# A change to a kernel

A Trainium2 kernel in raw Bass. Each change is traced through the code before it is run; then its result is given, and at the end why.

## The inputs

From the reference program:

~~~python
kernel_name = 'mk_recurrent_d1_jaxref_r4_a17ca3'
~~~

The reference program's inputs, by name, type and shape:

~~~text
L0_attn_x: float32 [4, 1024, 256]
L0_attn_Wq: float32 [256, 256]
L0_attn_Wk: float32 [256, 128]
L0_attn_Wv: float32 [256, 128]
L0_attn_Wo: float32 [256, 256]
L0_attn_lambda_q1: float32 [8]
L0_attn_lambda_k1: float32 [8]
L0_attn_lambda_q2: float32 [8]
L0_attn_lambda_k2: float32 [8]
L0_attn_rms_w: float32 [16]
L0_ffn_router_W: float32 [2, 256, 6]
L0_ffn_router_b: float32 [2, 6]
L0_ffn_gate_bias: float32 [2, 6]
L0_ffn_exp_Wup: float32 [6, 256, 256]
L0_ffn_exp_bup: float32 [6, 256]
L0_ffn_exp_Wg: float32 [6, 256, 256]
L0_ffn_exp_bg: float32 [6, 256]
L0_ffn_exp_Wdown: float32 [6, 256, 256]
L0_ffn_exp_bdown: float32 [6, 256]
L0_ffn_share_Wup: float32 [256, 512]
L0_ffn_share_bup: float32 [512]
L0_ffn_share_Wg: float32 [256, 256]
L0_ffn_share_bg: float32 [256]
L0_ffn_share_Wdown: float32 [256, 256]
L0_ffn_share_bdown: float32 [256]
L0_ffn_norm_w: float32 [2, 256]
~~~

## The kernel

This version passes the check below. Parts that the changes do not touch are left out, as marked.

~~~python
from contextlib import ExitStack
import math
import numpy as np
import concourse.bass as bass
from concourse import mybir
F32 = mybir.dt.float32
F32R = mybir.dt.float32r
BF16 = mybir.dt.bfloat16
U32 = mybir.dt.uint32
I32 = mybir.dt.int32
ALU = mybir.AluOpType
ACT = mybir.ActivationFunctionType
AX = mybir.AxisListType.X
P = 128
B, T, E = 4, 1024, 256
N = B * T
KT = E // P
C = 512
TB = C // P
NCH = N // C
NQ, NK, KVH, HD = 32, 16, 8, 8
VD = 2 * HD
MAPS = NQ // KVH
UNITS = B * KVH
NEXP, NSH, LAYERS = 6, 2, 2
# ... lines 26 to 29 left out
NEG = -1e30
SQ_MAX = 2.0 ** 64
PARTS = 3
PROWS = PARTS * PARTS * HD
SROWS = PROWS + PARTS
# ... lines 35 to 40 stand in the diff
assert len(MAXJ) == JOBS
SRING = 3
LEAD = 43
# ... lines 44 to 49 left out
XROW = E + 16
PAD_BLOCKS, PAD_STEP = 80, 10
assert NBLK <= PAD_BLOCKS and LAYERS * PAD_BLOCKS == PAD_STEP * (UNITS // 2)
NB = N // P
REGS = 8
SEND_FROM, SEND_EVERY = 18, 8
class Steps:
    def __init__(self, eng, sem):
        self.eng, self.sem, self.base, self.n = eng, sem, 0, 0
    def done(self, ins):
        self.n += 1
        ins.then_inc(self.sem, 1)
    def wait(self):
        self.eng.wait_ge(self.sem, self.base + self.n)
    def enter(self, turn, per):
        self.start = self.base + self.n
        self.base, self.n, self.per = self.start + turn * per, 0, per
    def leave(self, turns):
        assert self.n == self.per, (self.n, self.per)
        self.base, self.n = self.start + turns * self.per, 0
def build(nc, t, out):
    with ExitStack() as ctx:
        def sb(name, shape, dt=F32):
            return ctx.enter_context(nc.sbuf_tensor(name, shape, dt))
        def sem(name):
            return ctx.enter_context(nc.semaphore(name))
# ... lines 76 to 89 left out
        wv = sb("wv", [P, KT, P])
        wo = sb("wo", [P, KT, E])
        ident = sb("ident", [P, P])
        identb = sb("identb", [P, P], BF16)
        maskq = sb("maskq", [P, P], BF16)
        maskk = sb("maskk", [P, P], BF16)
        before = sb("before", [P, P], BF16)
        onesb = sb("onesb", [P, P], BF16)
        small = sb("small", [P, 512])
        rbuf = sb("rbuf", [P, 6400], F32R)
        gbuf = sb("gbuf", [P, 2 * TB * 2 * E + 4 * XROW])
        xw = sb("xw", [P, NB, XROW])
        fbuf = sb("fbuf", [P, 5632])
        rt = sb("rt", [P, 1216])
        selh = sb("selh", [P, NB, NEXP], BF16)
        slots = sb("slots", [P, 2, NB], U32)
        bidx = sb("bidx", [P, 4], U32)
        etab = sb("etab", [1, 72], I32)
        rw = sb("rw", [P, KT, LAYERS, NEXP])
        def carve(buf, sizes):
            views, at = [], 0
            for shape in sizes:
                n = int(np.prod(shape))
                v = buf[:, at:at + n]
                at += n
                names = "abcd"[:len(shape)]
                if len(shape) > 1:
                    v = v.rearrange(f"p ({' '.join(names)}) -> p {' '.join(names)}",
                                    **dict(zip(names, shape)))
                views.append(v)
            assert at <= buf.shape[1], (at, buf.shape)
            return views
# ... lines 122 to 132 stand in the diff
        qst1, kst1, qst0, kst0 = carve(rbuf[:, 0:6144].bitcast(BF16), [(2, MAPS, C), (2, T), (2, MAPS, C), (2, T)])
        qst, kst = (qst0, qst1), (kst0, kst1)
        probs, otsb, ot_e, attn_st, vu2 = carve(fbuf, [(PRING, C), (C,), (16, VD), (2, TB, 2 * VD), (512,)])
        vu = vu2.rearrange("p (a k d) -> p a k d", a=2, k=8)
# ... lines 137 to 140 left out
        gate, sel, runA, runB, gab, wab, ejf, tot, cum, base, hi32 = carve(rt, [
            (NB, NEXP), (NB, NEXP), (16 + NB, NEXP), (16 + NB, NEXP), (2, NB), (2, NB), (NBLK,),
            (NEXP,), (NEXP,), (NEXP,), (NB,)])
        run2 = rt[:, 2 * NB * NEXP:2 * NB * NEXP + 2 * (16 + NB) * NEXP]
        biased, cmp, r1, r2 = carve(runB.rearrange("p n e -> p (n e)"),
                                    [(TB, NEXP), (TB, NEXP, NEXP), (TB, NEXP), (TB, NEXP)])
        tmp = runB[:, 16:16 + NB]
        slot = runA[:, 16:16 + NB]
        xh, xl, bxh, bxl, brow, selb = carve(rbuf, [
            (2, KT, C), (2, KT, C), (2, KT, P), (2, KT, P), (3 * E,), (4, P)])
        yl, xg = carve(gbuf, [(2, TB, 2 * E), (4, XROW)])
        (xf, uacc, ub, uT, sq, nwb) = carve(fbuf, [(KT, C), (2, KT, C), (2, E), (2, E), (TB, E), (LAYERS, E)])
        su = carve(wqk, [(2, C)])[0]
        bsu = su[:, :, 0:E]
        bout = carve(wstage[:, :, :].rearrange("p a n -> p (a n)"), [(4, E)])[0]
        wupT = uacc
        braw, bdsb, bhi = fbuf[0:2 * NEXP, 0:3 * E], fbuf[0:2 * NEXP, 3 * E:4 * E], fbuf[0:2 * NEXP, 3072:3072 + 3 * E]
# ... lines 158 to 160 left out
        rsum, rarg, rfin, rexp = (wv[:, :, :].rearrange("p k n -> p (k n)")[:, 64 * i:64 * (i + 1)] for i in range(4))
        ain = rbuf[:, 0:2048].rearrange("p (a k n) -> p a k n", a=2, k=TB)
        xsum = rbuf[:, 2048:4096].rearrange("p (a k n) -> p a k n", a=2, k=TB)
        stash = wstage[:, :, :].rearrange("p a (k n) -> p a k n", k=2)
        aT = xf
        gT = ro
# ... lines 167 to 172 stand in the diff
        wproj_ready = sem("wproj_ready")
        dve_consts = sem("dve_consts")
        act_consts = sem("act_consts")
        dve_step = sem("dve_step")
        pool_step = sem("pool_step")
        wstage_in = [sem(f"wstage_in{s}") for s in range(2)]
# ... lines 179 to 185 stand in the diff
            sem("a_roped"), sem("a_high"), sem("a_rest"), sem("a_mid"), sem("a_split"), sem("a_vst"))
        a_qk_out = [sem(f"a_qk_out{h}") for h in range(2)]
        a_v_out = [sem(f"a_v_out{h}") for h in range(2)]
        b_zero = [sem(f"b_zero{p}") for p in range(2)]
# ... lines 190 to 192 left out
        b_scores, b_exp, b_pv = sem("b_scores"), sem("b_exp"), sem("b_pv")
# ... lines 194 to 221 left out
            sem("n_clamped"), sem("n_sq"), sem("n_arg"), sem("n_pow"), sem("n_out"))
        n_stored = [sem(f"n_stored{p}") for p in range(2)]
        d_ain, d_xin, d_out = ([sem(f"{n}{h}") for h in range(2)] for n in ("d_ain", "d_xin", "d_out"))
# ... lines 225 to 231 stand in the diff
        def set_ones(eng, par):
# ... lines 233 to 254 stand in the diff
            with nc.allow_non_contiguous_dma("small bias tables, router weights"):
                for k in range(KT):
                    load(bup[:, 0:NEXP, k], t["L0_ffn_exp_bup"][:, k * P:(k + 1) * P].rearrange("e p -> p e"))
                load(bup[:, NEXP:NE, :].rearrange("p e k -> p (e k)"),
# ... lines 259 to 266 stand in the diff
            load(tri, t["tri"].partition_broadcast(P))
            load(thr, t["thr"].partition_broadcast(P))
            load(enum, t["enum"].partition_broadcast(P))
            load(enine, t["enine"].partition_broadcast(P))
            load(jnum, t["jnum"].partition_broadcast(P))
            load(row_e, t["row_e"])
            load(row_hi[0:2 * NEXP], t["row_hi"])
            load(row_lo[0:2 * NEXP], t["row_lo"])
            assert n == N_CONSTS, n
            def stores(c, h):
                b, t0 = c // 2, C * h
                for a in range(2):
                    sp.wait_ge(a_split, 3 * c + a + 1)
                    for part in range(PARTS):
                        d = q_scr[part].rearrange("(d a) (b g) m t -> a d b (g m) t", a=2, b=B)
                        sp.dma_start(d[a, :, b, :, t0:t0 + C], q3[:, h, a, part]).then_inc(a_qk_out[h], 16)
                sp.wait_ge(a_split, 3 * (c + 1))
                for part in range(PARTS):
                    d = k_scr[:, part].rearrange("d (b g) s t -> d b (g s) t", b=B)
# ... lines 286 to 293 stand in the diff
                                     q_scr[:, :, u, :, ts].rearrange("a d m t -> (a d) m t")
                                     ).then_inc(b_qk_in[par][h], 16)
                        sp.dma_start(kst[par][PARTS * HD * r:PARTS * HD * (r + 1), :, ts],
                                     k_scr[:, :, u, :, ts].rearrange("d a s t -> (d a) s t")
                                     ).then_inc(b_qk_in[par][h], 16)
            def load_v(u, par):
                sp.dma_start(vu[:, par, :, 0:VD], v_scr[:, u].rearrange("(k p) d -> p k d", p=P)
# ... lines 301 to 306 left out
            sp.wait_ge(b_zero[0], 1)
            sp.wait_ge(consts_ready, 7)
            load_qk(0, 0)
# ... lines 310 to 316 left out
            sp.wait_ge(b_zero[1], 1)
# ... lines 318 to 322 left out
            def store_attn(u, h):
                sp.wait_ge(b_attn, 2 * u + h + 1)
                sp.dma_start(a_scr[h, :, :, u],
# ... lines 326 to 334 stand in the diff
                store_shift(u, par, 1)
                if not first:
# ... lines 337 to 354 left out
            sp.wait_ge(b_exp, JOBS * UNITS)
            sp.wait_ge(b_pv, JOBS * UNITS)
            sp.wait_ge(b_maxs, JOBS * UNITS)
# ... lines 358 to 416 left out
            for c in range(NCH):
                sp.wait_ge(x_sent[c], 16 * 2 * TB * LAYERS)
# ... lines 419 to 440 left out
            for c in range(NCH):
# ... lines 442 to 447 left out
                sp.dma_start(ov[c], xw[:, TB * c:TB * (c + 1), 0:E]).then_inc(d_out[c % 2], 16)
# ... lines 449 to 453 left out
        def _(pool):
            st = Steps(pool, pool_step)
            st.done(pool.memset(ident[:, :], 0.0))
            st.wait()
            pool.affine_select(out=ident[:, :], in_=ident[:, :], pattern=[[-1, P]], compare_op=ALU.not_equal,
                               fill=1.0, base=0, channel_multiplier=1).then_inc(ident_ready, 1)
            pool.wait_ge(wraw_in, 32)
            for k in range(KT):
# ... lines 462 to 465 left out
                raw = wstage[:, 1, k * P:(k + 1) * P].rearrange("p (h a d) -> p a d h", a=2, d=4)
                for s in range(2):
# ... lines 468 to 497 stand in the diff
            up += [t["L0_ffn_share_Wup"][:, E * s:E * (s + 1)] for s in range(NSH)]
            gate_w = [t["L0_ffn_exp_Wg"][e] for e in range(NEXP)] + [t["L0_ffn_share_Wg"]] * NSH
            down_w = [t["L0_ffn_exp_Wdown"][e] for e in range(NEXP)] + [t["L0_ffn_share_Wdown"]]
            pool.wait_ge(wproj_ready, 12)
            pool.wait_ge(a_split, 3 * NCH)
# ... lines 503 to 506 left out
            for e in range(NE):
# ... lines 508 to 516 left out
                pool.tensor_tensor(WZL[:, :, e, 0:E], raw[0], WZH[:, :, e, 0:E].bitcast(F32), ALU.subtract
# ... lines 518 to 522 left out
            def send_x(j):
                pool.wait_ge(r_slots, j + 1)
                for blk in range(NB):
                    for a in range(2):
                        if j == 0:
                            pool.wait_ge(b_exp, JOBS * SEND_FROM + SEND_EVERY * (2 * blk + a))
                        pool.indirect_dma_start(
                            xs_scr, bass.IndirectOffsetOnAxis(ap=slots[:, a, blk:blk + 1], axis=0), xw[:, blk, 0:E + 16], None
# ... lines 531 to 538 left out
            def norm_power(c, piece):
# ... lines 540 to 542 left out
                pool.tensor_tensor(rarg[:, cols], rarg[:, cols], epow, ALU.pow).then_inc(n_pow, 1)
            def inv_rms(n):
# ... lines 545 to 549 left out
                st.done(pool.tensor_scalar(ssq[:, n % 2], ssq[:, n % 2], 1.0 / E, 1e-6, ALU.mult, ALU.add))
                st.wait()
                pool.tensor_tensor(rsx[:, n % 2], ssq[:, n % 2], epow[:, 0:TB], ALU.pow).then_inc(m_rs, 1)
# ... lines 553 to 565 left out
            def finish(c):
                pool.wait_ge(d_sg, c + 1)
                pool.wait_ge(d_xin[c % 2], 16 * (c // 2 + 1))
                pool.tensor_tensor(xw[:, TB * c:TB * (c + 1), 0:E], gT[:, c % 2].rearrange("p (k n) -> p k n", k=TB),
                                   xres[c % 2].rearrange("p (k n) -> p k n", k=TB), ALU.add).then_inc(d_fin, 1)
# ... lines 571 to 576 left out
        def _(pe):
            def turn_x(c, h):
                pe.wait_ge(a_normed, TB * (c + 1))
                if not (isinstance(c, int) and c == 0):
                    pe.wait_ge(a_xt, KT * c)
                for m in range(KT):
                    for k in range(TB):
                        last = pe.transpose(ps[:, m, k * P:(k + 1) * P], xw[:, TB * c + k, m * P:(m + 1) * P], ident[:, :])
                last.then_inc(a_transposed, 1)
# ... lines 586 to 599 stand in the diff
                                         start=(k == 0), stop=(k == KT - 1))
                last.then_inc(a_proj_k, 1)
                if not first:
                    pe.wait_ge(a_vst, c)
                for tb in range(TB):
                    for k in range(KT):
                        last = pe.matmul(ps[:, 6, tb * P:(tb + 1) * P], xst[:, h, k, tb * P:(tb + 1) * P], wv[:, k],
# ... lines 607 to 610 left out
                for tb in range(TB):
                    for k in range(KT):
                        last = pe.matmul(ps[:, TR, 8 * tb:8 * tb + NEXP], xst[:, h, k, tb * P:(tb + 1) * P], rw[:, k, 0],
                                         start=(k == 0), stop=(k == KT - 1))
                last.then_inc(r_logits, 1)
# ... lines 616 to 622 stand in the diff
            turn_x(2, 0)
            for b in range(1, B - 1):
                project(2 * b, 0)
                turn_x(2 * b + 1, 1)
                project(2 * b + 1, 1)
                turn_x(2 * b + 2, 0)
            project(NCH - 2, 0)
            turn_x(NCH - 1, 1)
# ... lines 631 to 637 stand in the diff
            def max_matmul(u, par, s, first=False):
                i, piece, m = MAXJ[s]
                if s == 0:
# ... lines 641 to 643 left out
                if not (first and s < SRING):
                    pe.wait_ge(b_maxed, JOBS * u + s + 1 - SRING)
# ... lines 646 to 651 left out
                if diag:
                    ins = pe.matmul(o[:, width - P:width], identb[:, :], maskq[:, :], start=False, stop=True)
                ins.then_inc(b_maxs, 1)
            def scores(u, par, s, first):
                (h, j), m = GROUPS[s // MAPS], s % MAPS
                if s in (0, MAPS * 4):
                    pe.wait_ge(b_shift_in[par][h], 48 * (u // 2 + 1))
                if not (first and s < SRING):
                    pe.wait_ge(b_exp, JOBS * u + s + 1 - SRING)
                t0 = max(0, P * j - C * h)
                o = ps[:, ST + s % SRING, t0:C]
                diag = P * j >= C * h
                ins = pe.matmul(o, kst[par][0:SROWS, m % 2, P * j:P * (j + 1)], qst[par][0:SROWS, h, m, t0:C],
                                start=True, stop=not diag)
                if diag:
                    ins = pe.matmul(o[:, 0:P], identb[:, :], maskk[:, :], start=False, stop=True)
                ins.then_inc(b_scores, 1)
            def values(u, par, s, first):
                (h, j), m = GROUPS[s // MAPS], s % MAPS
                if s == 0:
                    pe.wait_ge(b_v_in[par], 16 * (u // 2 + 1))
                if s in (0, MAPS * 4) and not (first and s == 0):
                    pe.wait_ge(b_ot_out, 2 * u + h)
                pe.wait_ge(b_exp, JOBS * u + s + 1)
# ... lines 676 to 678 left out
            def turn_shift(u, h):
                if h == 0:
                    pe.wait_ge(b_maxed, JOBS * u + MAXA)
# ... lines 682 to 740 left out
            pe.wait_ge(b_exp, JOBS * UNITS)
            pe.wait_ge(b_maxed, JOBS * UNITS)
# ... lines 743 to 959 left out
        @block.scalar
        def _(act):
# ... lines 962 to 968 stand in the diff
                    act.wait_ge(r_logits, c - 1)
                for m in range(KT):
                    act.copy(xst[:, h, m], ps[:, m]).then_inc(a_xt, 1)
# ... lines 972 to 976 left out
            def part_of(h, tile, part):
                return q3[:, h, tile, part] if tile < 2 else k3[:, h, part]
            def high_part(c, h, tile):
                act.wait_ge(a_roped, 3 * c + tile + 1)
                if tile == 0 and c >= 2:
                    act.wait_ge(a_qk_out[h], 144 * (c // 2))
                act.copy(part_of(h, tile, 0), roped[tile]).then_inc(a_high, 1)
            def mid_part(c, h, tile):
                act.wait_ge(a_rest, 3 * c + tile + 1)
                act.copy(part_of(h, tile, 1), roped[tile]).then_inc(a_mid, 1)
            def a_step(c, h, ahead=2):
                if ahead > 1:
                    act.dma_start(xin[:, h], x_v[h, c // 2 + 1]).then_inc(a_xin[h], 16)
# ... lines 990 to 1009 stand in the diff
                a_step(2 * b + 1, 1)
            a_step(NCH - 2, 0, 1)
            a_step(NCH - 1, 1, 0)
            act.wait_ge(a_split, 3 * NCH)
            act.wait_ge(a_transposed, NCH)
            def ot_evacuate(u, h):
                act.wait_ge(b_pv, JOBS * u + (16 if h == 0 else JOBS))
# ... lines 1017 to 1019 left out
            def unit(u, par, first, last=False):
                for s in range(JOBS):
                    if first and s == ROUTE_AT[5]:
                        route_exp(0)
                    (h, j), m = GROUPS[s // MAPS], s % MAPS
                    act.wait_ge(b_scores, JOBS * u + s + 1)
                    if m == 0 and not (first and s < PRING):
                        act.wait_ge(b_pv, JOBS * u + s - MAPS)
                    t0 = max(0, P * j - C * h)
                    act.activation(probs[:, s % PRING, t0:C], ps[:, s % SRING, t0:C], ACT.Exp, scale=SCALE
# ... lines 1030 to 1160 left out
        def _(dve):
            st = Steps(dve, dve_step)
            def go(ins):
                st.done(ins)
                st.wait()
            def make_consts():
                dve.wait_ge(consts_in, 16 * N_CONSTS)
                st.done(dve.memset(bupm, 0.0))
                st.done(dve.memset(etab[:, :], 0))
                for i in range(2):
                    st.done(dve.tensor_tensor(lamp[:, i], lamv[:, 2 * i], lamv[:, 2 * i + 1], ALU.mult))
                st.done(dve.tensor_scalar(rmsw, rmsw, 1.0 - LAMBDA_INIT, None, ALU.mult))
                st.wait()
                st.done(dve.tensor_reduce(lams, lamp, AX, ALU.add))
                st.wait()
                for k in range(KT):
                    for half in range(2):
                        at = 12 * k + NEXP * half
                        dve.tensor_copy(bupm.rearrange("p (e n) -> p e n", n=25)[:, :, at:at + 1], bup[:, 0:NEXP, k:k + 1]
                                        ).then_inc(f_bupm, 1)
                dve.tensor_scalar(wo[:, :, :].rearrange("p k n -> p (k n)"), wo[:, :, :].rearrange("p k n -> p (k n)"),
                                  rmsw, None, ALU.mult).then_inc(dve_consts, 1)
# ... lines 1183 to 1237 stand in the diff
                dve.tensor_tensor(g, ps[:, TR, 0:8 * TB].rearrange("p (n e) -> p n e", e=8)[:, :, 0:NEXP],
                                  rb[:, j].unsqueeze(1).broadcast_to((P, TB, NEXP)), ALU.add).then_inc(r_gate, 1)
                dve.wait_ge(r_gate, NCH * j + c + 1)
                go(dve.tensor_tensor(biased, g, gb[:, j].unsqueeze(1).broadcast_to((P, TB, NEXP)), ALU.add))
                go(dve.tensor_tensor(cmp, biased.unsqueeze(2).broadcast_to((P, TB, NEXP, NEXP)),
                                     biased.unsqueeze(3).broadcast_to((P, TB, NEXP, NEXP)), ALU.is_gt))
                go(dve.tensor_tensor(cmp, cmp, upper.unsqueeze(1).broadcast_to((P, TB, NEXP, NEXP)), ALU.mult))
                st.done(dve.tensor_reduce(r1, cmp, AX, ALU.add))
                go(dve.tensor_reduce(r2, cmp.rearrange("p n e j -> p n j e"), AX, ALU.add))
                go(dve.tensor_tensor(r1, r1, r2, ALU.subtract))
                st.done(dve.tensor_tensor(sel[:, TB * c:TB * (c + 1)], r1,
                                          thr.unsqueeze(1).broadcast_to((P, TB, NEXP)), ALU.is_lt))
            def blocks(v):
                return v.unsqueeze(1).broadcast_to((P, NB, NEXP))
            def experts(v):
                return v.unsqueeze(2).broadcast_to((P, NB, NEXP))
            def chosen(j):
                st.wait()
                st.done(dve.memset(runA[:, 0:16], 0.0))
                st.done(dve.memset(runB[:, 0:16], 0.0))
                dve.tensor_copy(selh[:, :, :], sel).then_inc(r_sel, 1)
            def route(j, part):
                counts = ps[:, TR, NB * NEXP:2 * NB * NEXP].rearrange("p (n e) -> p n e", e=NEXP)
                low = xw[:, :, E + 1]
                if part == 0:
                    dve.wait_ge(r_ranked, j + 1)
                    go(dve.tensor_copy(runA[:, 16:], counts))
                    for a, b, by in ((runA, runB, 1), (runB, runA, 2), (runA, runB, 4), (runB, runA, 8)):
                        go(dve.tensor_tensor(b[:, 16:], a[:, 16:], a[:, 16 - by:16 + NB - by], ALU.add))
                elif part == 1:
                    go(dve.tensor_tensor(runB[:, 16:], runA[:, 16:], runA[:, 0:NB], ALU.add))
                    go(dve.tensor_scalar(tot, runB[:, 15 + NB], 1.0 / P, 0.5 - 0.5 / P, ALU.mult, ALU.add))
                    go(dve.tensor_scalar(tot, tot, 2.0 ** 23, None, ALU.add))
                    go(dve.tensor_scalar(tot, tot, 2.0 ** 23, None, ALU.subtract))
                    st.done(dve.tensor_tensor(slot, runB[:, 16:], counts, ALU.subtract))
# ... lines 1273 to 1276 left out
                elif part == 2:
# ... lines 1278 to 1285 left out
                    go(dve.tensor_tensor(slot, slot, blocks(base), ALU.add))
                    go(dve.tensor_tensor(tmp, sel, blocks(enum), ALU.mult))
                    go(dve.tensor_reduce(hi32, tmp, AX, ALU.max))
                elif part in (3, 4):
# ... lines 1290 to 1292 left out
                    go(dve.tensor_tensor(tmp, tmp, slot, ALU.mult))
                    go(dve.tensor_reduce(gab[:, a], tmp, AX, ALU.add))
                    last = dve.tensor_copy(slots[:, a], gab[:, a])
                    if a == 0:
                        st.done(last)
# ... lines 1298 to 1300 left out
                    st.wait()
                    go(dve.tensor_tensor(tmp, blocks(enum), experts(mine), ALU.is_equal))
                    go(dve.tensor_tensor(tmp, tmp, gate, ALU.mult))
                    go(dve.tensor_reduce(gab[:, a], tmp, AX, ALU.add))
                elif part == 5:
                    peak = tmp[:, 0:6, :].rearrange("p n e -> p (n e)")[:, 0:NB]
                    go(dve.tensor_tensor(peak, gab[:, 0], gab[:, 1], ALU.max))
                    dve.tensor_tensor(gab, gab, peak.unsqueeze(1).broadcast_to((P, 2, NB)), ALU.subtract
# ... lines 1309 to 1311 left out
                    go(dve.tensor_tensor(each, jnum.unsqueeze(2).broadcast_to((P, NBLK, NEXP - 1)),
                                         cum[:, 0:NEXP - 1].unsqueeze(1).broadcast_to((P, NBLK, NEXP - 1)), ALU.is_ge))
                    go(dve.tensor_reduce(ejf, each, AX, ALU.add))
                    dve.tensor_scalar(etab[:, 0:NBLK], ejf[0:1], 512.0, None, ALU.mult).then_inc(r_table, 1)
                else:
                    total = hi32
                    dve.wait_ge(r_exp, j + 1)
# ... lines 1319 to 1333 stand in the diff
                dve.wait_ge(b_maxs, JOBS * u + s + 1)
                n = 4 * m + i % 4
                dve.tensor_reduce(mx[:, i // 4, piece, n:n + 1], ps[:, SRING + s % SRING, 0:width], AX, ALU.max,
                                  negate=True).then_inc(b_maxed, 1)
            def shift_full(u):
                dve.wait_ge(b_maxed, JOBS * (u + 1))
                dve.tensor_tensor(mx[:, 1, 0], mx[:, 1, 0], mx[:, 1, 1], ALU.min).then_inc(b_mfull, 1)
            def shift_rows(u, h, par, first):
# ... lines 1342 to 1344 left out
                full, rest = ps[0:16, TR, 0:P], mrest[:, h]
                go(dve.tensor_copy(mrows[:, h, 0], full))
                go(dve.tensor_tensor(rest, full, mrows[:, h, 0], ALU.subtract))
                go(dve.tensor_copy(mrows[:, h, 1], rest))
                dve.tensor_tensor(mrows[:, h, 2], rest, mrows[:, h, 1], ALU.subtract).then_inc(b_mrows, 1)
            def combine(u, h, first):
                dve.wait_ge(b_ot_turned, 2 * u + h + 1)
                v = ps[:, TR, :].rearrange("p (n d) -> p n d", d=32)
                go(dve.reciprocal(rec[:, :], v[:, :, VD]))
                r2v = rec[:, :].rearrange("p (n c) -> p n c", c=2)[:, :, 1]
                go(dve.tensor_scalar(r2v, r2v, lamneg, None, ALU.mult))
                dve.tensor_tensor(ot_e, v[:, :, 0:VD], rec[:, :].unsqueeze(2).broadcast_to((P, 16, VD)), ALU.mult
# ... lines 1357 to 1362 left out
                dve.tensor_tensor(attn_st[:, h].rearrange("p k (r d) -> p (k r) d", r=2), ev[:, :, 0], ev[:, :, 1],
                                  ALU.add).then_inc(b_attn, 1)
            def unit(u, par, first, last):
                for s in range(JOBS):
                    w = s + LEAD
                    if w < JOBS:
# ... lines 1369 to 1400 left out
            def fold_low(e):
                dve.wait_ge(f_high, e + 1)
                dve.tensor_tensor(WZL[:, :, e, E:2 * E], ps[:, e % 2].rearrange("p (k n) -> p k n", k=KT),
                                  WZH[:, :, e, E:2 * E].bitcast(F32), ALU.subtract).then_inc(f_low, 1)
# ... lines 1405 to 1417 left out
            for e in range(NE):
                fold_low(e)
                if e == NEXP:
                    dve.wait_ge(f_prod, e + 1)
                    dve.tensor_tensor(bzs.rearrange("p s k -> p k s"), ps[:, 4, 0:NSH * KT].rearrange("p (k s) -> p k s", k=KT),
                                      bgs.unsqueeze(2).broadcast_to((P, KT, NSH)), ALU.add).then_inc(f_share, 1)
# ... lines 1424 to 1429 left out
            def rows_gated(turn):
# ... lines 1431 to 1433 left out
                dve.tensor_tensor(ub[:, turn % 2], bsu[:, turn % 2], ps[:, turn % 2, 0:E], ALU.mult).then_inc(e_u, 1)
# ... lines 1435 to 1440 left out
            def rows_index(j, q):
# ... lines 1442 to 1446 left out
                dve.scalar_tensor_tensor(bidx[:, turn % 4:turn % 4 + 1], meta[:, E + 1:E + 2], ejf[:, q:q + 1],
                                         meta[:, E:E + 1], ALU.is_lt, ALU.add).then_inc(e_idx, 1)
            def norm(c, part):
# ... lines 1450 to 1459 left out
                else:
                    dve.wait_ge(n_pow, 4 * (c + 1))
                    st.wait()
# ... lines 1463 to 1465 left out
                    dve.tensor_tensor(ro[:, c % 2].rearrange("p (n d) -> p n d", d=VD),
                                      ra[:, c % 2].rearrange("p (n d) -> p n d", d=VD),
                                      rarg.unsqueeze(2).broadcast_to((P, TB * E // VD, VD)), ALU.mult).then_inc(n_out, 1)
# ... lines 1469 to 1489 left out
            def gated(n, i):
# ... lines 1491 to 1494 left out
                if s == 0:
# ... lines 1496 to 1499 left out
                    dve.scalar_tensor_tensor(uacc[:, n % 2, m], h, b, su[:, m], ALU.add, ALU.mult).then_inc(s_u, 1)
                else:
                    go(dve.scalar_tensor_tensor(su[:, m], h, b, su[:, m], ALU.add, ALU.mult))
                    dve.wait_ge(s_u, 4 * n + m + 1)
                    dve.tensor_tensor(uacc[:, n % 2, m], uacc[:, n % 2, m], su[:, m], ALU.add).then_inc(s_u, 1)
# ... lines 1505 to 1516 left out
            def combine(n):
# ... lines 1518 to 1520 left out
                for a in range(2):
                    for k in range(TB):
                        row = xw[:, TB * c + k, 0:E]
                        into = row if n < NCH or a == 1 else xsum[:, n % 2, k].bitcast(F32)
                        ins = dve.scalar_tensor_tensor(row, yl[:, n % 2, k, E * a:E * (a + 1)],
# ... lines 1526 to 1530 left out
                    if a == 0:
                        st.wait()
# ... lines 1533 to 1566 left out
            def weigh(c):
# ... lines 1568 to 1570 left out
                dve.tensor_tensor(gT[:, c % 2].rearrange("p (k n) -> p k n", k=TB), xw[:, TB * c:TB * (c + 1), 0:E],
                                  nwb[:, 1].unsqueeze(1).broadcast_to((P, TB, E)), ALU.mult).then_inc(d_nw, 1)
            def apply(c):
# ... lines 1574 to 1577 left out
                dve.tensor_tensor(gT[:, par], gT[:, par], s, ALU.mult).then_inc(d_sg, 1)
# ... lines 1579 to 1624 left out
~~~

## The check

Each version is built for the chip and then run in the instruction-level simulator with its race detector on. The run must end, and the outputs must be finite and agree with the reference within bounds. A version can fail by a data race, a semaphore race, a deadlock, NaN or inf, wrong values, a read of memory that it has not written, or a refusal by the build. The simulator fills memory that was never written with NaN and refuses most reads of bytes that still belong to an earlier tile.

## Change 1, to the kernel above

~~~diff
--- before.py
+++ after.py
@@ -35,6 +35,7 @@
 ONES_FROM = 64
 GROUPS = [(h, j) for h in range(2) for j in range(4 * (h + 1))]
 JOBS = MAPS * len(GROUPS)
+LATE = GROUPS.index((1, 4))
 MAXJ = [(i, 0, m) for i in range(4) for m in range(MAPS)] + \
        [(i, p, m) for i in range(4, 8) for p in range(2) for m in range(MAPS)]
 MAXA = 4 * MAPS
@@ -122,11 +123,11 @@
         (lamv, lamp, lams, lame, lamneg, sgn, bup, bgs, rmsw, mv, bst, rst, rb, gb, upper, thr, enum, enine, tri,
          jnum, bzs, bupm, epow, row_e, row_hi, row_lo, ssq, rsx) = carve(small, [
             (4, HD), (2, HD), (2,), (2,), (1,), (1,), (NE, KT), (KT,), (1,),
-            (TB, 2), (TB, 6), (TB,), (LAYERS, NEXP), (LAYERS, NEXP), (NEXP, NEXP), (NEXP,), (NEXP,), (NEXP,),
+            (2, TB, 2), (TB, 6), (2, TB), (LAYERS, NEXP), (LAYERS, NEXP), (NEXP, NEXP), (NEXP,), (NEXP,), (NEXP,),
             (NEXP, NEXP), (NBLK,), (NSH, KT), (NEXP * 25,), (16,), (1,), (1,), (1,), (2, 4), (2, 4)])
         wq, wk = (wqk[:, 512 * i:512 * (i + 1)].rearrange("p (k a n) -> p k a n", k=KT, a=2) for i in range(2))
         q3, k3 = carve(gbuf[:, 0:4608].bitcast(BF16), [(2, 2, PARTS, C), (2, PARTS, C)])
-        xin, xst, ropeB = carve(fbuf, [(2, TB, E), (2, KT, C), (C,)])
+        xin, xst, *ropeB = carve(fbuf, [(2, TB, E), (2, KT, C), (C,), (C,), (C,)])
         cosT, sinT, *roped = carve(WD[:, :, :, :].rearrange("p e k n -> p (e k n)"),
                                    [(T,), (T,), (C,), (C,), (C,)])
         vst = wstage[:, :, :].rearrange("p a (k n) -> p a k n", k=TB)
@@ -167,6 +168,7 @@
         xres = (fbuf[:, 3072:4096], wstage[:, :, :].rearrange("p a n -> p (a n)"))
         ps = ctx.enter_context(nc.psum_tensor("ps", [P, 8, 512], F32))
         consts_in = sem("consts_in")
+        early_in = sem("early_in")
         wraw_in = sem("wraw_in")
         ident_ready = sem("ident_ready")
         consts_ready = sem("consts_ready")
@@ -179,7 +181,7 @@
         wstage_used = [sem(f"wstage_used{s}") for s in range(2)]
         wup_split, wdown_in = sem("wup_split"), sem("wdown_in")
         a_xin = [sem(f"a_xin{h}") for h in range(2)]
-        a_stats, a_sd = sem("a_stats"), sem("a_sd")
+        a_stats, a_sd, a_rstd, a_prod = sem("a_stats"), sem("a_sd"), sem("a_rstd"), sem("a_prod")
         a_normed, a_transposed, a_xt = sem("a_normed"), sem("a_transposed"), sem("a_xt")
         a_proj_q, a_proj_k, a_proj_v = sem("a_proj_q"), sem("a_proj_k"), sem("a_proj_v")
         a_roped, a_high, a_rest, a_mid, a_split, a_vst = (
@@ -225,7 +227,7 @@
         d_turned, d_aT, d_proj, d_nw, d_g, d_sg, d_fin = (
             sem("d_turned"), sem("d_aT"), sem("d_proj"), sem("d_nw"), sem("d_g"), sem("d_sg"), sem("d_fin"))
         block = ctx.enter_context(nc.Block())
-        N_CONSTS = 27
+        N_EARLY, N_CONSTS = 6, 21
         TOTAL = LAYERS * NCH
         TURNS = LAYERS * NBLK
         TR = 7
@@ -233,22 +235,26 @@
             eng.memset(kst[par][ONES_FROM:ONES_FROM + 32], 1.0).then_inc(b_zero[par], 1)
         @block.sync
         def _(sp):
+            x_v = t["L0_attn_x"].rearrange("b (h k p) e -> h b p k e", h=2, p=P)
+            sp.dma_start(xin[:, 0], x_v[0, 0]).then_inc(a_xin[0], 16)
             sp.dma_start(wstage[:, 0, :].rearrange("p (k n) -> p k n", k=KT),
                          t["L0_attn_Wq"].rearrange("(k p) n -> p k n", p=P)).then_inc(wraw_in, 16)
             sp.dma_start(wstage[:, 1, 0:KT * P].rearrange("p (k n) -> p k n", k=KT),
                          t["L0_attn_Wk"].rearrange("(k p) n -> p k n", p=P)).then_inc(wraw_in, 16)
-            x_v = t["L0_attn_x"].rearrange("b (h k p) e -> h b p k e", h=2, p=P)
-            for h in range(2):
-                sp.dma_start(xin[:, h], x_v[h, 0]).then_inc(a_xin[h], 16)
+            sp.dma_start(xin[:, 1], x_v[1, 0]).then_inc(a_xin[1], 16)
+            sp.dma_start(cosT, t["rope_cos"]).then_inc(early_in, 16)
+            sp.dma_start(sinT, t["rope_sin"]).then_inc(early_in, 16)
+            sp.dma_start(sgn, t["rope_sign"]).then_inc(early_in, 16)
+            sp.dma_start(wv[:, :, :], t["L0_attn_Wv"].rearrange("(k p) n -> p k n", p=P)).then_inc(early_in, 16)
+            with nc.allow_non_contiguous_dma("router weights"):
+                for j in range(LAYERS):
+                    sp.dma_start(rw[:, :, j], t["L0_ffn_router_W"][j].rearrange("(k p) e -> p k e", p=P)
+                                 ).then_inc(early_in, 16)
             n = 0
             def load(dst, src):
                 nonlocal n
                 n += 1
                 sp.dma_start(dst, src).then_inc(consts_in, 16)
-            load(wv[:, :, :], t["L0_attn_Wv"].rearrange("(k p) n -> p k n", p=P))
-            load(cosT, t["rope_cos"])
-            load(sinT, t["rope_sin"])
-            load(sgn, t["rope_sign"])
             load(wo[:, :, :], t["L0_attn_Wo"].rearrange("(k p) n -> p k n", p=P))
             for i, name in enumerate(("q1", "k1", "q2", "k2")):
                 load(lamv[:, i], t["L0_attn_lambda_" + name].partition_broadcast(P))
@@ -259,8 +265,6 @@
                      t["L0_ffn_share_bup"].rearrange("(e p) -> p e", p=P))
                 load(bgs, t["L0_ffn_share_bg"].rearrange("(k p) -> p k", p=P))
                 load(rmsw, t["L0_attn_rms_w"].partition_broadcast(P // VD).unsqueeze(2))
-                for j in range(LAYERS):
-                    load(rw[:, :, j], t["L0_ffn_router_W"][j].rearrange("(k p) e -> p k e", p=P))
             load(rb, t["L0_ffn_router_b"].partition_broadcast(P))
             load(gb, t["L0_ffn_gate_bias"].partition_broadcast(P))
             load(upper, t["upper"].partition_broadcast(P))
@@ -286,8 +290,10 @@
                     sp.dma_start(d[:, b, :, t0:t0 + C], k3[:, h, part]).then_inc(a_qk_out[h], 16)
                 sp.wait_ge(a_vst, c + 1)
                 sp.dma_start(v_scr[t0:t0 + C, KVH * b:KVH * (b + 1)].rearrange("(k p) g d -> p k (g d)", p=P), vst[:, h]).then_inc(a_v_out[h], 16)
-            def load_qk(u, par):
+            def load_qk(u, par, reuse=None):
                 for h in range(2):
+                    if reuse is not None:
+                        sp.wait_ge(b_scores, JOBS * reuse - (JOBS - MAPS * LATE if h == 0 else 0))
                     ts = slice(C * h, C * (h + 1))
                     for r in range(PARTS):
                         sp.dma_start(qst[par][r:PROWS:PARTS, h],
@@ -326,9 +332,7 @@
                              attn_st[:, h]).then_inc(b_attn_out[h], 16)
             def unit(u, par, first, last):
                 if not last:
-                    if not first:
-                        sp.wait_ge(b_scores, JOBS * u)
-                    load_qk(u + 1, 1 - par)
+                    load_qk(u + 1, 1 - par, None if first else u)
                     if not first:
                         sp.wait_ge(b_pv, JOBS * u)
                     load_v(u + 1, 1 - par)
@@ -468,30 +472,54 @@
                     dst = wk[:, k, s].rearrange("p (d a h) -> p a d h", d=4, a=2)
                     for a in range(2):
                         pool.tensor_copy(dst[:, a], raw[:, a ^ s]).then_inc(wproj_ready, 1)
-            st.done(pool.memset(identb[:, :], 0.0))
-            st.done(pool.memset(maskq[:, :], 0.0))
-            st.done(pool.memset(maskk[:, :], 0.0))
-            st.done(pool.memset(before[:, :], 1.0))
-            pool.memset(onesb[:, :], 1.0).then_inc(consts_ready, 1)
-            pool.memset(epow, -0.5).then_inc(consts_ready, 1)
-            st.done(pool.memset(vu[:, :, :, :], 0.0))
-            st.wait()
-            pool.affine_select(out=identb[:, :], in_=identb[:, :], pattern=[[-1, P]], compare_op=ALU.not_equal,
-                               fill=1.0, base=0, channel_multiplier=1).then_inc(consts_ready, 1)
-            pool.affine_select(out=maskq[:, :], in_=maskq[:, :], pattern=[[-1, P]], compare_op=ALU.is_ge,
-                               fill=NEG, base=0, channel_multiplier=1).then_inc(consts_ready, 1)
-            pool.affine_select(out=maskk[:, :], in_=maskk[:, :], pattern=[[1, P]], compare_op=ALU.is_ge,
-                               fill=NEG, base=0, channel_multiplier=-1).then_inc(consts_ready, 1)
-            pool.affine_select(out=before[:, :], in_=before[:, :], pattern=[[1, P]], compare_op=ALU.is_gt,
-                               fill=0.0, base=0, channel_multiplier=-1).then_inc(consts_ready, 1)
-            pool.memset(vu[:, :, :, VD:VD + 1], 1.0).then_inc(consts_ready, 1)
-            st.done(pool.iota(slots[:, 0], [[2 * P, NB]], base=0, channel_multiplier=2))
-            st.wait()
-            st.done(pool.memset(xw[:, :, E + 1:E + 16], 0.0))
-            st.done(pool.tensor_copy(xw[:, :, E], slots[:, 0]))
-            st.wait()
-            set_ones(pool, 1)
-            pool.wait_ge(b_zero[1], 1)
+            def add(c, tile):
+                pool.wait_ge(a_prod, 6 * c + 2 * tile + 2)
+                pool.tensor_tensor(roped[tile], roped[tile], ropeB[tile], ALU.subtract if tile == 1 else ALU.add
+                                   ).then_inc(a_roped, 1)
+            def low_part(c, h, tile):
+                pool.wait_ge(a_mid, 3 * c + tile + 1)
+                to = q3[:, h, tile] if tile < 2 else k3[:, h]
+                pool.tensor_tensor(to[:, 2], roped[tile], to[:, 1], ALU.subtract).then_inc(a_split, 1)
+            def normed(c, h):
+                pool.wait_ge(a_rstd, c - 1)
+                for k in range(TB):
+                    pool.tensor_scalar(xw[:, TB * c + k, 0:E], xin[:, h, k], mv[:, h, k, 0:1], rst[:, h, k:k + 1],
+                                       ALU.subtract, ALU.mult).then_inc(a_normed, 1)
+            def constants():
+                st.done(pool.memset(identb[:, :], 0.0))
+                st.done(pool.memset(maskq[:, :], 0.0))
+                st.done(pool.memset(maskk[:, :], 0.0))
+                st.done(pool.memset(before[:, :], 1.0))
+                pool.memset(onesb[:, :], 1.0).then_inc(consts_ready, 1)
+                pool.memset(epow, -0.5).then_inc(consts_ready, 1)
+                st.done(pool.memset(vu[:, :, :, :], 0.0))
+                st.wait()
+                pool.affine_select(out=identb[:, :], in_=identb[:, :], pattern=[[-1, P]], compare_op=ALU.not_equal,
+                                   fill=1.0, base=0, channel_multiplier=1).then_inc(consts_ready, 1)
+                pool.affine_select(out=maskq[:, :], in_=maskq[:, :], pattern=[[-1, P]], compare_op=ALU.is_ge,
+                                   fill=NEG, base=0, channel_multiplier=1).then_inc(consts_ready, 1)
+                pool.affine_select(out=maskk[:, :], in_=maskk[:, :], pattern=[[1, P]], compare_op=ALU.is_ge,
+                                   fill=NEG, base=0, channel_multiplier=-1).then_inc(consts_ready, 1)
+                pool.affine_select(out=before[:, :], in_=before[:, :], pattern=[[1, P]], compare_op=ALU.is_gt,
+                                   fill=0.0, base=0, channel_multiplier=-1).then_inc(consts_ready, 1)
+                pool.memset(vu[:, :, :, VD:VD + 1], 1.0).then_inc(consts_ready, 1)
+                st.done(pool.iota(slots[:, 0], [[2 * P, NB]], base=0, channel_multiplier=2))
+                st.wait()
+                st.done(pool.memset(xw[:, :, E + 1:E + 16], 0.0))
+                st.done(pool.tensor_copy(xw[:, :, E], slots[:, 0]))
+                st.wait()
+                set_ones(pool, 1)
+                pool.wait_ge(b_zero[1], 1)
+            for c in range(NCH):
+                for tile in range(3):
+                    add(c, tile)
+                low_part(c, c % 2, 0)
+                low_part(c, c % 2, 1)
+                if c + 2 < NCH:
+                    normed(c + 2, c % 2)
+                low_part(c, c % 2, 2)
+                if c == 0:
+                    constants()
             for h in range(2):
                 pool.wait_ge(a_v_out[h], 16 * B)
             up = [t["L0_ffn_exp_Wup"][e] for e in range(NEXP)]
@@ -586,14 +614,14 @@
             def project(c, h, first=False):
                 pe.wait_ge(a_xt, KT * (c + 1))
                 if not first:
-                    pe.wait_ge(a_roped, 3 * c - 1)
+                    pe.wait_ge(a_prod, 6 * c - 2)
                 for a in range(2):
                     for k in range(KT):
                         last = pe.matmul(ps[:, 2 + a, :], wq[:, k, a], xst[:, h, k],
                                          start=(k == 0), stop=(k == KT - 1))
                 last.then_inc(a_proj_q, 1)
                 if not first:
-                    pe.wait_ge(a_roped, 3 * c)
+                    pe.wait_ge(a_prod, 6 * c)
                 for s in range(2):
                     for k in range(KT):
                         last = pe.matmul(ps[:, 4 + s, :], wk[:, k, s], xst[:, h, k],
@@ -616,7 +644,7 @@
             pe.wait_ge(ident_ready, 1)
             turn_x(0, 0)
             pe.wait_ge(wproj_ready, 12)
-            pe.wait_ge(consts_in, 16 * N_CONSTS)
+            pe.wait_ge(early_in, 16 * N_EARLY)
             project(0, 0, True)
             turn_x(1, 1)
             project(1, 1)
@@ -631,7 +659,7 @@
             project(NCH - 1, 1)
             pe.wait_ge(consts_ready, 7)
             pe.wait_ge(r_gate, NCH)
-            pe.wait_ge(a_roped, 3 * NCH)
+            pe.wait_ge(a_prod, 6 * NCH)
             pe.wait_ge(a_vst, NCH)
             pe.wait_ge(a_xt, KT * NCH)
             ST, MX, OT = 0, SRING, 6
@@ -962,7 +990,7 @@
             x_v = t["L0_attn_x"].rearrange("b (h k p) e -> h b p k e", h=2, p=P)
             def deviation(c):
                 act.wait_ge(a_stats, c + 1)
-                act.activation(rst, mv[:, :, 1], ACT.Sqrt).then_inc(a_sd, 1)
+                act.activation(rst[:, c % 2], mv[:, c % 2, :, 1], ACT.Sqrt).then_inc(a_sd, 1)
             def copy_turned(c, h):
                 act.wait_ge(a_transposed, c + 1)
                 if c >= 2:
@@ -990,20 +1018,20 @@
                 high_part(c, h, 0)
                 copy_v(c, h)
                 high_part(c, h, 1)
-                mid_part(c, h, 0)
                 if ahead > 0:
                     copy_turned(c + 1, 1 - h)
-                high_part(c, h, 2)
-                mid_part(c, h, 1)
-                mid_part(c, h, 2)
                 if ahead > 1:
                     deviation(c + 2)
+                for tile in range(3):
+                    mid_part(c, h, tile)
+                    if tile == 0:
+                        high_part(c, h, 2)
             deviation(0)
             copy_turned(0, 0)
             deviation(1)
+            a_step(0, 0)
             act.wait_ge(dve_consts, 1)
             act.activation(lame, lams, ACT.Exp).then_inc(act_consts, 1)
-            a_step(0, 0)
             a_step(1, 1)
             for b in range(1, B - 1):
                 a_step(2 * b, 0)
@@ -1183,55 +1211,42 @@
                 dve.wait_ge(act_consts, 1)
                 go(dve.tensor_tensor(lamneg, lame[:, 1:2], lame[:, 0:1], ALU.subtract))
                 go(dve.tensor_scalar(lamneg, lamneg, -LAMBDA_INIT, None, ALU.add))
-            def norm_chunk(c, h):
+            def stats(c, h):
                 dve.wait_ge(a_xin[h], 16 * (c // 2 + 1))
                 for k in range(TB):
                     st.done(dve.bn_stats(bst[:, k], xin[:, h, k]))
                 st.wait()
-                st.done(dve.tensor_copy(rst[:, 0:1], bst[:, 0, 0:1]))
+                if c >= 2:
+                    dve.wait_ge(a_normed, TB * (c - 1))
                 for k in range(TB):
-                    st.done(dve.bn_aggr(mv[:, k], bst[:, k]))
+                    st.done(dve.bn_aggr(mv[:, h, k], bst[:, k]))
                 st.wait()
-                dve.tensor_scalar(mv[:, :, 1], mv[:, :, 1], 1e-5, None, ALU.add).then_inc(a_stats, 1)
+                dve.tensor_scalar(mv[:, h, :, 1], mv[:, h, :, 1], 1e-5, None, ALU.add).then_inc(a_stats, 1)
+            def normed(c, h):
                 dve.wait_ge(a_sd, c + 1)
-                go(dve.reciprocal(rst, rst))
+                go(dve.reciprocal(rst[:, h], rst[:, h]))
                 for k in range(TB):
-                    dve.tensor_scalar(xw[:, TB * c + k, 0:E], xin[:, h, k], mv[:, k, 0:1], rst[:, k:k + 1],
+                    dve.tensor_scalar(xw[:, TB * c + k, 0:E], xin[:, h, k], mv[:, h, k, 0:1], rst[:, h, k:k + 1],
                                       ALU.subtract, ALU.mult).then_inc(a_normed, 1)
-            def rope_chunk(c, h):
+            def products(c, h, tile):
                 ts = slice(C * h, C * (h + 1))
                 cs, sn = cosT[:, ts], sinT[:, ts]
-                dve.wait_ge(a_proj_q, c + 1)
-                def rest(tile):
-                    dve.wait_ge(a_high, 3 * c + tile + 1)
-                    hi = q3[:, h, tile, 0] if tile < 2 else k3[:, h, 0]
-                    dve.tensor_tensor(roped[tile], roped[tile], hi, ALU.subtract).then_inc(a_rest, 1)
-                def low_part(tile):
-                    dve.wait_ge(a_mid, 3 * c + tile + 1)
-                    to = q3[:, h, tile] if tile < 2 else k3[:, h]
-                    dve.tensor_tensor(to[:, 2], roped[tile], to[:, 1], ALU.subtract).then_inc(a_split, 1)
-                for tile in range(3):
-                    if tile == 2:
-                        dve.wait_ge(a_proj_k, c + 1)
-                    one, two = ((2, 3), (3, 2), (4, 5))[tile]
-                    if c > 0:
-                        dve.wait_ge(a_split, 3 * (c - 1) + tile + 1)
-                    st.done(dve.tensor_tensor(roped[tile], ps[:, one], cs, ALU.mult))
-                    if tile > 0 or c > 0:
-                        dve.wait_ge(a_roped, 3 * c + tile)
-                    if tile < 2:
-                        st.done(dve.tensor_tensor(ropeB, ps[:, two], sn, ALU.mult))
-                    else:
-                        st.done(dve.scalar_tensor_tensor(ropeB, ps[:, two], sgn, sn, ALU.mult, ALU.mult))
-                    st.wait()
-                    dve.tensor_tensor(roped[tile], roped[tile], ropeB, ALU.subtract if tile == 1 else ALU.add
-                                      ).then_inc(a_roped, 1)
-                    if tile > 0:
-                        rest(tile - 1)
-                low_part(0)
-                rest(2)
-                low_part(1)
-                low_part(2)
+                if tile == 0:
+                    dve.wait_ge(a_proj_q, c + 1)
+                if tile == 2:
+                    dve.wait_ge(a_proj_k, c + 1)
+                one, two = ((2, 3), (3, 2), (4, 5))[tile]
+                if c > 0:
+                    dve.wait_ge(a_split, 3 * (c - 1) + tile + 1)
+                dve.tensor_tensor(roped[tile], ps[:, one], cs, ALU.mult).then_inc(a_prod, 1)
+                if tile < 2:
+                    dve.tensor_tensor(ropeB[tile], ps[:, two], sn, ALU.mult).then_inc(a_prod, 1)
+                else:
+                    dve.scalar_tensor_tensor(ropeB[tile], ps[:, two], sgn, sn, ALU.mult, ALU.mult).then_inc(a_prod, 1)
+            def rest(c, h, tile):
+                dve.wait_ge(a_high, 3 * c + tile + 1)
+                hi = q3[:, h, tile, 0] if tile < 2 else k3[:, h, 0]
+                dve.tensor_tensor(roped[tile], roped[tile], hi, ALU.subtract).then_inc(a_rest, 1)
             def select(j, c):
                 dve.wait_ge(r_logits, NCH * j + c + 1)
                 g = gate[:, TB * c:TB * (c + 1)]
@@ -1319,15 +1334,30 @@
                     go(dve.tensor_tensor(total, wab[:, 0], wab[:, 1], ALU.add))
                     go(dve.reciprocal(total, total))
                     go(dve.tensor_tensor(wab, wab, total.unsqueeze(1).broadcast_to((P, 2, NB)), ALU.mult))
-            norm_chunk(0, 0)
+            stats(0, 0)
+            normed(0, 0)
             set_ones(dve, 0)
-            norm_chunk(1, 1)
-            make_consts()
+            stats(1, 1)
+            normed(1, 1)
+            dve.wait_ge(early_in, 16 * N_EARLY)
             for c in range(NCH):
-                rope_chunk(c, c % 2)
+                h = c % 2
+                products(c, h, 0)
+                products(c, h, 1)
                 if c + 2 < NCH:
-                    norm_chunk(c + 2, c % 2)
-                select(0, c)
+                    stats(c + 2, h)
+                products(c, h, 2)
+                rest(c, h, 0)
+                rest(c, h, 1)
+                if c + 2 < NCH:
+                    dve.wait_ge(a_sd, c + 3)
+                    dve.reciprocal(rst[:, h], rst[:, h]).then_inc(a_rstd, 1)
+                if c > 0:
+                    select(0, c)
+                rest(c, h, 2)
+                if c == 0:
+                    make_consts()
+                    select(0, c)
             def reduce_max(u, s):
                 i, piece, m = MAXJ[s]
                 width = min(512, P * (i + 1) - 512 * piece)
~~~

### Trace

1. The diff in its order.
 - LATE = GROUPS.index((1, 4)).
 - `small`: mv (TB,2)→(2,TB,2), rst (TB,)→(2,TB).
 - `fbuf`: ropeB becomes three tiles of C columns.
 - New semaphores early_in, a_rstd, a_prod. N_CONSTS 27→21, N_EARLY 6.
 - SP: x load first; cos, sin, sgn, wv, rw on early_in.
 - load_qk takes `reuse`, with a wait per half; SP unit drops its own wait.
 - Pool: rope add, low_part and normed for chunks 2 to 7; the constant setup moves into `constants()`, called after chunk 0.
 - PE: bank waits on a_prod; early_in in place of consts_in.
 - ACT: deviation indexed by half, a_step reordered, Exp moved after a_step(0,0).
 - DVE: stats, normed, products, rest; make_consts moved after chunk 0.

2. Space in `small`, 512 columns. Taking NE as 8, the sizes before mv sum to 73; mv 16, bst 24, rst 8 give 121; rb 12, gb 12, upper 36, thr/enum/enine 18, tri 36 give 235; bzs 4, bupm 150, epow 16, three single columns, ssq 8, rsx 8 give 424 plus NBLK. `etab[:, 0:NBLK]` of a 72-wide tensor bounds NBLK by 72, so at most 496. It fits.

3. Space in `fbuf`, 5632 columns. xin takes 2·4·256 = 2048 (0:2048), xst 2·2·512 = 2048 (2048:4096), ropeB[0] 4096:4608, ropeB[1] 4608:5120, ropeB[2] 5120:5632. The carve assert `at <= buf.shape[1]` passes with nothing left over. Question: does another view of fbuf live during the projection phase? `probs, otsb, ot_e, attn_st, vu2 = carve(fbuf, ...)` is such a view. Before vu2 stand PRING·512 + 512 + 256 + 256 columns, so vu2 is at PRING·512+1024, 512 wide. PRING is in a left-out line. The same assert bounds it by 8, and the ring wait `b_pv, JOBS * u + s - MAPS`, made once per four maps, needs PRING of at least 8 to protect slot s+3. That puts vu2 at 5120:5632, exactly ropeB[2]. For any smaller PRING vu2 still lies on xin, xst or ropeB, since these now fill all of fbuf. Earlier ropeB ended at 4608, leaving 5120:5632 free.

4. Who writes vu and when. `constants()` holds `st.done(pool.memset(vu[:, :, :, :], 0.0))` and `pool.memset(vu[:, :, :, VD:VD + 1], 1.0)`. Pool calls it at c = 0, after `low_part(c, c % 2, 2)`. Chunk 0's own use of ropeB[2] is over: add(0,2) read it, and a_mid ≥ 3 follows from a_roped. So the memset is safe against chunk 0.

5. DVE at c = 1 runs `products(1, 1, 2)`, which writes ropeB[2] by `scalar_tensor_tensor(ropeB[tile], ps[:, two], sgn, sn, ...)`. Its waits: a_proj_k ≥ 2 and a_split ≥ 3·0+2+1 = 3. a_split reaches 3 on completion of Pool's low_part(0,0,2), the instruction before constants(). Does anything else put DVE behind the memset? a_proj_k comes from PE project(1,1), gated by a_xt and a_prod ≥ 4 and 6; PE waits on consts_ready only after project(NCH-1). Before this write DVE also passes make_consts (consts_in, act_consts), select(0,0) (r_logits, r_gate) and stats(3,1) (a_xin, a_normed ≥ 8, DVE's own increments from chunks 0 and 1). None is a signal from constants(). So Pool's memsets of 5120:5632 and DVE's write of the same bytes are unordered: write against write on two engines. The Trainium skill states that each engine has its own instruction stream and that engines synchronize only through semaphores.

6. Consequence beyond the race: even if the memset lands first, products for chunks 1 to 7 overwrite column VD of vu. load_v writes only `vu[:, par, :, 0:VD]`, and the ones column is the denominator read as `v[:, :, VD]` in combine. No later set of it is printed. Wrong sums would follow, after the race.

7. Possible earlier stop: deadlock in chunk 0. DVE does products 0 and 1, stats(2), products 2, rest 0 and 1, then waits a_sd ≥ 3. stats(2) needs a_xin[0] ≥ 32, from the load ACT issues in a_step(0,0), and a_normed ≥ 4. ACT runs high 0, copy_v, high 1, copy_turned(1) (PE turn_x(1) after project(0)), then deviation(2) on a_stats ≥ 3. high 0 and 1 need a_roped from Pool adds, which need a_prod 2 and 4. No cycle. Mid 0 needs a_rest 1, high 2 needs a_roped 3, mid 2 needs rest(0,0,2), issued before make_consts. ACT waits dve_consts only after a_step(0,0), and make_consts then waits act_consts. It closes.

8. Middle trip c = 3. Pool normed(5,1) waits a_rstd ≥ 4, the increment DVE makes at c = 3 after its reciprocal. mv[:, 1] for chunk 5 was written by stats(5) after a_normed ≥ 16, which covers chunk 3. Increments of a_normed by DVE (8) precede Pool's first through a_rstd ≥ 1. At c = 6 and 7 neither stats nor normed runs, and a_normed ends at 32. These hold. The operands of the moved Pool instructions are all in SBUF, so Pool touches no PSUM.

9. PE bank waits: banks 2 and 3 are free after products of tiles 0 and 1, a_prod ≥ 6(c-1)+4 = 6c-2; banks 4 and 5 after 6c. Both match. early_in counts cos, sin, sgn, wv and two rw loads: six, equal to N_EARLY. DVE waits for all before reading cosT.

10. load_qk: LATE = 8, MAPS·LATE = 32, JOBS = 48. Half 0 waits for 48u - 16 scores, that is unit u-1 through group (1,3), the last reader of key columns 0:512; q half 0 is last read earlier, by group (0,3). Half 1 waits for 48u. PE completes matmuls in order, as the Trainium skill's TensorE page states, so the reuse holds.

11. Ranking. The fault met first is the overlap of vu with the widened rope scratch: Pool's memset in constants() against DVE's products(1,1,2), with no wait on any printed path. The lost ones column would come later. The forecast is a data race.

Verdict before the run: it fails with a data race (chance of passing: 3 in 100).

### Result

The version failed with a data race.

~~~text
RaceCondition: Single-core race (core 0)
WRITE(fbuf) without proper synchronization with prior op WRITE(fbuf) which is Pool instruction #36, but this WRITE is only synchronized with Pool instructions through #29.
Prior Instruction I-1060 :  PL Memset out=[dt.float32@fbuf_set+5120:[[5632, 128], [1, 512]]] mode=Const constant=0  update:S[pool_step]++1
Current Instruction I-16106 : DVE TensorScalarPtr out=[dt.float32@fbuf_set+5120:[[5632, 128], [1, 512]]] in=[dt.float32@ps_set+2560:[[4096, 128], [1, 512]], dt.float32@small_set+53:[[512, 128], [1, 1]], dt.float32@WD_set+1536:[[3584, 128], [1, 512]]] op0=AluOpType.mult reverse0=False op1=AluOpType.mult reverse1=False apply_transpose=False is_tensor_scalar_addr=False is_scalar_tensor_tensor=True is_tensor_tensor_scan=False negate_second_output=False  update:S[a_prod]++1
~~~

## Why change 1 failed

Another version passed the same check. Against the failing version:

~~~diff
--- before.py
+++ after.py
@@ -127,7 +127,8 @@
             (NEXP, NEXP), (NBLK,), (NSH, KT), (NEXP * 25,), (16,), (1,), (1,), (1,), (2, 4), (2, 4)])
         wq, wk = (wqk[:, 512 * i:512 * (i + 1)].rearrange("p (k a n) -> p k a n", k=KT, a=2) for i in range(2))
         q3, k3 = carve(gbuf[:, 0:4608].bitcast(BF16), [(2, 2, PARTS, C), (2, PARTS, C)])
-        xin, xst, *ropeB = carve(fbuf, [(2, TB, E), (2, KT, C), (C,), (C,), (C,)])
+        xin, xst, *ropeB = carve(fbuf, [(2, TB, E), (2, KT, C), (C,), (C,)])
+        ropeB += carve(gbuf[:, 4608:5120], [(C,)])
         cosT, sinT, *roped = carve(WD[:, :, :, :].rearrange("p e k n -> p (e k n)"),
                                    [(T,), (T,), (C,), (C,), (C,)])
         vst = wstage[:, :, :].rearrange("p a (k n) -> p a k n", k=TB)
~~~

`xin, xst, *ropeB = carve(fbuf, [..., (C,), (C,), (C,)])` places `ropeB[2]` at 4096 + 2·512 = 5120, up to 5632. The message's prior write, Pool's `pool.memset(vu[:, :, :, :], 0.0)`, covers the same fbuf 5120 with 512 columns.

`constants()` now runs after Pool's `low_part(0, 0, 2)`. DVE's `products(1, 1, 2)` waits for `a_proj_k` ≥ 2, which PE gives without waiting for `constants()`, and for `a_split` ≥ 3, which that `low_part` supplies. Six Pool instructions from `identb` to `epow` come next and the `vu` memset is the seventh: 29 + 7 = 36, matching "#36" against "through #29". No wait orders that memset with I-16106, the `scalar_tensor_tensor` reading `sgn` at small 53. The deciding rule is the skill's: engines synchronize only through semaphores.

The kernel before the change also set `vu` early, but its single `ropeB` ended at 4608, so nothing overlapped.

The repair's `ropeB += carve(gbuf[:, 4608:5120], [(C,)])` moves the third tile behind `q3, k3`, which end at 4608. That cures the overlap.

A chip would be harmed, by the code: from chunk 2 the products wait on `a_split` increments that Pool issues after `constants()`, so they overwrite the column of ones that `load_v` does not refill. Not run.

The trace in hindsight. Step 5 decided it: `a_split` ≥ 3 comes from `low_part(0,0,2)`, before the memset, and "through #29" confirms it. 

Step 3 rested on PRING, whose line is left out. The message's fbuf offset 5120 settles it: 8·512 + 1024 = 5120, so PRING is 8.

Step 6 named a second fault, the lost ones column. It has the same root, and the passing version does not have it, since `ropeB[2]` no longer lies on `vu`. The recounts in steps 2 (424 plus NBLK), 8 and 10 hold. The passing version keeps the waits cleared in steps 7 to 10, and they drew no objection there.

To carry over. When a change adds scratch tiles to a buffer carved into several views, check every other view's initialised bytes against the new tiles. Do so above all when the same change moves that initialisation into the scratch's lifetime.
